# Propagation by count matrices: node values carried to the matmuls as two scaled float16 parts instead of three bfloat16 parts

A Trainium2 kernel in raw Bass, reviewed for correctness before it was run.

## The reference

~~~python
import numpy as np
import jax
import jax.numpy as jnp
def _softmax(x, axis=-1):
    return jax.nn.softmax(x, axis=axis)
def _gelu(x):
    return jax.nn.gelu(x, approximate=True)
def _silu(x):
    return jax.nn.silu(x)
def _sigmoid(x):
    return jax.nn.sigmoid(x)
def _layernorm(x, axis=-1, eps=1e-05):
    m = jnp.mean(x, axis=axis, keepdims=True)
    v = jnp.var(x, axis=axis, keepdims=True)
    return (x - m) / jnp.sqrt(v + eps)
def _scatter_add(tgt, idx, src, axis=0):
    return tgt.at[idx].add(src)
def _segment_sum(src, seg, n):
    return jax.ops.segment_sum(src, seg, n)
kernel_name = 'mk_gnn_preln_d2_gnn_r8_6e089a'
def setup_inputs(seed: int=0):
    np.random.seed(seed)
    _w = jnp.asarray
    def _rec_inputs():
        import jax
        import jax.numpy as jnp
        _gk = jax.random.key(seed)
        x = -0.0007083 + 1.001 * jax.random.normal(jax.random.fold_in(_gk, 1), (6250, 48), jnp.float32)
        src = jax.random.randint(jax.random.fold_in(_gk, 2), (200000,), 0, 6250, jnp.int32)
        dst = jax.random.randint(jax.random.fold_in(_gk, 3), (200000,), 0, 6250, jnp.int32)
        _o = jnp.argsort(dst, stable=True)
        src = src[_o]
        dst = dst[_o]
        edge_attr_40 = jax.random.uniform(jax.random.fold_in(_gk, 12), (200000, 40), jnp.float32, 0.0, 1)
        edge_weight = jax.random.uniform(jax.random.fold_in(_gk, 14), (200000,), jnp.float32, 0.0, 6.99999)
        node_type_119 = jax.random.randint(jax.random.fold_in(_gk, 15), (6250,), 0, 119, jnp.int32)
        node_vec = jax.random.uniform(jax.random.fold_in(_gk, 16), (6250,), jnp.float32, 0.0, 1.49999)
        return (x, src, dst, edge_attr_40, edge_weight, node_type_119, node_vec)
    x, src, dst, edge_attr_40, edge_weight, node_type_119, node_vec = _rec_inputs()
    def _L0_gnn_setup():
        import jax, jax.numpy as jnp
        import numpy as np
        CUTOFF = 6.0
        LN_EPS = 1e-05
        key = jax.random.key(seed)
        ks = jax.random.split(key, 16)
        N, E, H, R, NEL, G = (6250, 100000, 48, 40, 119, 32)
        inp = {'h': jax.random.normal(ks[0], (N, H), jnp.float32), 'edge_index': jax.random.randint(ks[1], (2, E), 0, N, jnp.int64), 'edge_attr': jax.random.uniform(ks[2], (E, R), jnp.float32), 'distances': jax.random.uniform(ks[3], (E,), jnp.float32) * 7.0, 'atom_z': jax.random.randint(ks[4], (N,), 0, NEL, jnp.int64), 'node_mult': jax.random.uniform(ks[5], (N,), jnp.float32) + 0.5, 'batch': jnp.zeros((N,), jnp.int64), 'W1': jax.random.normal(ks[6], (H, R), jnp.float32) / np.sqrt(R), 'b1': jax.random.normal(ks[7], (H,), jnp.float32) * 0.01, 'W2': jax.random.normal(ks[8], (H, H), jnp.float32) / np.sqrt(H), 'b2': jax.random.normal(ks[9], (H,), jnp.float32) * 0.01, 'emb': jax.random.normal(ks[10], (NEL, G), jnp.float32) * 0.01, 'adaptW': jax.random.normal(ks[11], (G, G), jnp.float32) * 0.01, 'gamma': jnp.ones((H,), jnp.float32), 'beta': jnp.zeros((H,), jnp.float32)}
        return inp
    _L0_gnn_all = _L0_gnn_setup()
    _L0_gnn_in = {k: v for k, v in _L0_gnn_all.items() if k in ('W1', 'b1', 'W2', 'b2', 'emb', 'adaptW', 'gamma', 'beta')}
    del _L0_gnn_all
    def _L1_gnn_setup():
        import jax, jax.numpy as jnp
        import numpy as np
        N = 12500
        E = 200000
        D = 48
        K = 5
        ALPHA = 0.8
        key = jax.random.key(seed)
        k1, k2 = jax.random.split(key)
        x = jax.random.normal(k1, (N, D), dtype=jnp.float32)
        edge_index = jax.random.randint(k2, (2, E), 0, N, dtype=jnp.int32)
        return {'x': x, 'edge_index': edge_index}
    _L1_gnn_all = _L1_gnn_setup()
    _L1_gnn_in = {k: v for k, v in _L1_gnn_all.items() if k in ()}
    del _L1_gnn_all
    return {'x': x, 'src': src, 'dst': dst, 'edge_attr_40': edge_attr_40, 'edge_weight': edge_weight, 'node_type_119': node_type_119, 'node_vec': node_vec, 'L0_gnn_W1': _L0_gnn_in['W1'], 'L0_gnn_b1': _L0_gnn_in['b1'], 'L0_gnn_W2': _L0_gnn_in['W2'], 'L0_gnn_b2': _L0_gnn_in['b2'], 'L0_gnn_emb': _L0_gnn_in['emb'], 'L0_gnn_adaptW': _L0_gnn_in['adaptW'], 'L0_gnn_gamma': _L0_gnn_in['gamma'], 'L0_gnn_beta': _L0_gnn_in['beta']}
def reference(x, src, dst, edge_attr_40, edge_weight, node_type_119, node_vec, L0_gnn_W1, L0_gnn_b1, L0_gnn_W2, L0_gnn_b2, L0_gnn_emb, L0_gnn_adaptW, L0_gnn_gamma, L0_gnn_beta):
    import jax
    import jax.numpy as jnp
    def _L0_gnn_ref(h, edge_index, edge_attr, distances, atom_z, node_mult, batch, W1, b1, W2, b2, emb, adaptW, gamma, beta):
        import jax, jax.numpy as jnp
        import numpy as np
        CUTOFF = 6.0
        LN_EPS = 1e-05
        src, dst = (edge_index[0], edge_index[1])
        N = h.shape[0]
        gate = jax.nn.silu(edge_attr @ W1.T + b1) @ W2.T + b2
        ei = emb[atom_z[src]]
        ej = emb[atom_z[dst]]
        adapt_logit = jnp.sum(ei * (ej @ adaptW.T), axis=-1, keepdims=True)
        gate = gate + adapt_logit
        cw = jnp.where(distances < CUTOFF, 0.5 * (jnp.cos(jnp.pi * distances / CUTOFF) + 1.0), 0.0)
        mj = node_mult[dst]
        msg = gate * h[dst] * (cw * mj)[:, None]
        agg = jax.ops.segment_sum(msg, src, num_segments=N)
        tot = jax.ops.segment_sum(mj, src, num_segments=N)
        agg = agg / jnp.clip(tot, 1e-08, None)[:, None]
        x = h + agg
        mu = jnp.mean(x, axis=-1, keepdims=True)
        var = jnp.mean(jnp.square(x - mu), axis=-1, keepdims=True)
        return (x - mu) / jnp.sqrt(var + LN_EPS) * gamma + beta
    def _L1_gnn_ref(x, edge_index):
        import jax, jax.numpy as jnp
        import numpy as np
        N = 12500
        E = 200000
        D = 48
        K = 5
        ALPHA = 0.8
        n = x.shape[0]
        loops = jnp.arange(n, dtype=edge_index.dtype)
        row = jnp.concatenate([edge_index[0], loops])
        col = jnp.concatenate([edge_index[1], loops])
        deg = jax.ops.segment_sum(jnp.ones(row.shape, x.dtype), col, num_segments=n)
        dinv = jnp.where(deg > 0, jax.lax.rsqrt(deg), jnp.zeros((), x.dtype))
        w = dinv[row] * dinv[col]
        def step(h, _):
            m = jax.ops.segment_sum(w[:, None] * h[row], col, num_segments=n)
            h = (1.0 - ALPHA) * m + ALPHA * x
            return (h, None)
        h, _ = jax.lax.scan(step, x, None, length=K)
        return h
    edge_index = jnp.stack([src, dst])
    batch0 = jnp.zeros((6250,), jnp.int32)
    h = jnp.maximum(_layernorm(x, axis=-1), 0.0)
    x = x + _L0_gnn_ref(h, edge_index, edge_attr_40, edge_weight, node_type_119, node_vec, batch0, L0_gnn_W1, L0_gnn_b1, L0_gnn_W2, L0_gnn_b2, L0_gnn_emb, L0_gnn_adaptW, L0_gnn_gamma, L0_gnn_beta)
    h = jnp.maximum(_layernorm(x, axis=-1), 0.0)
    x = x + _L1_gnn_ref(h, edge_index)
    return x
_drawn_inputs = setup_inputs
def setup_inputs(seed=0):
    import zlib
    import numpy as np
    out = dict(_drawn_inputs(seed))
    spreads = {'L0_gnn_gamma': (1.0, 0.2), 'L0_gnn_beta': (0.0, 0.1)}
    factors = {'edge_attr_40': 5.164,
     'edge_weight': 4.252,
     'node_vec': 5.912,
     'L0_gnn_b1': 185.517,
     'L0_gnn_b2': 64.0,
     'L0_gnn_emb': 64.0,
     'L0_gnn_adaptW': 64.0}
    for name, (base, spread) in spreads.items():
        noise = np.random.default_rng([zlib.crc32(name.encode()), seed]).standard_normal(out[name].shape)
        drawn = base * np.exp(spread * noise) if base else spread * noise
        out[name] = jnp.asarray(drawn.astype(out[name].dtype))
    for name, factor in factors.items():
        out[name] = (out[name] * factor).astype(out[name].dtype)
    return out
~~~

## The kernel before

This version passed the check below.

Parts that the change does not touch are left out, as marked.

~~~python
from contextlib import ExitStack
import concourse.bass as bass
from concourse import mybir
F32 = mybir.dt.float32
BF16 = mybir.dt.bfloat16
I32 = mybir.dt.int32
I16 = mybir.dt.int16
F16 = mybir.dt.float16
F8 = mybir.dt.float8e4
ALU = mybir.AluOpType
ACT = mybir.ActivationFunctionType
AX = mybir.AxisListType
P = 128
N = 6250
E = 200000
H = 48
R = 40
NEL = 119
G = 32
TE = 125
LO = N // TE
HT = 8
HE = HT * TE
BT = 2 * HT
NB = E // (BT * TE)
T = E // TE
GW = H + 1 + NEL
ACC_ROWS = 6400
NTAB = HT
K = 5
GN = 8
GT = 3
HG = 4
NG = HG * E // HE
QG = 7
FINE = 16
ALPHA = 0.8
CUTOFF = 6.0
LN_EPS = 1e-5
PI = 3.141592653589793
ROUND = 12582912.0
def build(nc, x, src, dst, edge_attr, edge_weight, node_type, node_vec, W1, b1, W2, b2, emb, adaptW,
          gamma, beta, out):
    node_tab = nc.dram_tensor("node_tab", (N, GW), F32).ap()
    node_parts = nc.dram_tensor("node_parts", (N + P, 3 * GW), BF16).ap()
    y_tab = nc.dram_tensor("y_tab", (N, H), F32).ap()
    logit_tab = nc.dram_tensor("logit_tab", (NEL, NEL), F32).ap()
    msg_acc = [nc.dram_tensor(f"msg_acc{i}", (ACC_ROWS, H + 1), F32).ap() for i in range(NTAB)]
    prop_acc = [nc.dram_tensor(f"prop_acc{i}", (ACC_ROWS, H), F32).ap() for i in range(NTAB)]
    src_rows = nc.dram_tensor("src_rows", (T, TE), I16).ap()
    dst_rows = nc.dram_tensor("dst_rows", (T, TE), I16).ap()
    hi_rows = nc.dram_tensor("hi_rows", (T, TE), BF16).ap()
    code_pairs = nc.dram_tensor("code_pairs", (E + GT * P, 2), F32).ap()
    first_edges = nc.dram_tensor("first_edges", (QG * P,), I32).ap()
    counts = nc.dram_tensor("counts", (TE + 1, NG * GN * LO // 2), I16).ap()
    sum_tab = nc.dram_tensor("sum_tab", (N, H + 1), F32).ap()
    with ExitStack() as ctx:
        def sb(name, shape, dt=F32):
            return ctx.enter_context(nc.sbuf_tensor(name, shape, dt))
        def sem(name):
            return ctx.enter_context(nc.semaphore(name))
# ... lines 62 to 92 left out
        stat = sb("stat", [TE, 4, LO])
        dinv = sb("dinv", [TE, LO])
        src_i = sb("src_i", [P, T], I32)
        dst_i = sb("dst_i", [P, T], I32)
# ... lines 97 to 106 left out
        def layer_norm(v, xin, y, sq):
            def bc(a):
                return a.unsqueeze(2).to_broadcast([TE, LO, H])
            link(v.tensor_reduce(stat[:, 0, :], xin, AX.X, ALU.add))
            link(v.tensor_scalar(stat[:, 1, :], stat[:, 0, :], 1.0 / H, None, ALU.mult))
            link(v.tensor_tensor(y, xin, bc(stat[:, 1, :]), ALU.subtract))
            link(v.tensor_tensor(sq, y, y, ALU.mult))
            link(v.tensor_reduce(stat[:, 2, :], sq, AX.X, ALU.add))
# ... lines 115 to 124 left out
        with ExitStack() as setup:
            def ssb(name, shape, dt=F32):
                return setup.enter_context(nc.sbuf_tensor(name, shape, dt))
# ... lines 128 to 155 left out
            ps_row = setup.enter_context(nc.psum_tensor("ps_row", [P, 2, 4, P], F32))
            ps_q = setup.enter_context(nc.psum_tensor("ps_q", [P, 512], F32))
            ps_l = setup.enter_context(nc.psum_tensor("ps_l", [P, 512], F32))
            ps_first = setup.enter_context(nc.psum_tensor("ps_first", [P, 4, 512], F32))
# ... lines 160 to 167 left out
            WEIGHTS = 12
            with nc.allow_non_contiguous_dma(reason="weights of a few KB, transposed once"), nc.Block() as block:
# ... lines 170 to 230 left out
                def _(a):
# ... lines 232 to 254 left out
                    a.activation(near[:, :], wt_c[:, :], ACT.Sin, bias=half_pi[0:TE, :],
                                 scale=-PI / CUTOFF).then_inc(sined, 1)
                    root(a, 1)
                    a.wait_ge(loaded_weights, 16 * WEIGHTS)
# ... lines 259 to 285 left out
                def _(v):
# ... lines 287 to 304 left out
                    link(v.tensor_copy(dst_c[:, :], dst_i[0:TE, :]))
                    link(v.tensor_scalar(near[:, :], src_c[:, :], (TE - 1) / 2, 1.0 / TE, ALU.subtract, ALU.mult))
                    link(v.tensor_scalar(lo_c[:, :], near[:, :], ROUND, ROUND, ALU.add, ALU.subtract))
                    link(v.scalar_tensor_tensor(hi_c[:, :], lo_c[:, :], -float(TE), src_c[:, :], ALU.mult, ALU.add))
                    v.sem_inc(cols_ready, 1)
# ... lines 310 to 322 left out
                    for c in range(QG + 1):
                        link(v.tensor_scalar(below[:, :].rearrange("p (a b) -> p a b", a=4), ps_first[:, :, 0:T // 4],
                                             group_node[:, c:c + 1], 0.0, ALU.is_lt, ALU.add,
                                             accum_out=tiles_below[:, c:c + 1]))
                    link(v.tensor_scalar(tile_at[:, :], tiles_below[:, :], 1.0, 0.0, ALU.subtract, ALU.max))
                    link(v.tensor_copy(tile_at_i[:, :], tile_at[:, :]))
                    v.sem_inc(tile_known, 1)
# ... lines 330 to 333 left out
                    v.tensor_scalar(window_col[:, :], ps_l[:, 128:128 + NB], part_idx[:, :], None, ALU.add)
                    link(v.tensor_tensor(window_f[:, 1, :], window_f[:, 1, :], window_f[:, 0, :], ALU.subtract))
                    link(v.tensor_reduce(window_f[:, 0, 0:1], window_f[:, 1, :], AX.X, ALU.max))
                    link(v.tensor_scalar(flags[0:1, 2:3], window_f[:, 0, 0:1], float(P), None, ALU.is_ge))
# ... lines 338 to 344 left out
                    v.sem_inc(first_known, 1)
                    link(v.tensor_tensor(below[:, 0:QG], first_at[:, 1:QG + 1], first_at[:, 0:QG], ALU.subtract))
                    link(v.tensor_reduce(tiles_below[:, 0:1], below[:, 0:QG], AX.X, ALU.max))
                    link(v.tensor_scalar(flags[:, 1:2], tiles_below[:, 0:1], float(GT * P), None, ALU.is_gt))
# ... lines 349 to 366 left out
        with ExitStack() as splitting:
            part = [splitting.enter_context(nc.sbuf_tensor(f"part{k}", [TE, LO, GW], BF16)) for k in range(3)]
            part_ready, parts_out = sem("part_ready"), sem("parts_out")
            with nc.Block() as block:
                @block.sync
                def _(sp):
                    sp.dma_start(node_parts[N:N + P, :], zeros[:, 0:3 * GW // 2].bitcast(BF16)).then_inc(parts_out, 16)
                    for k in range(3):
                        sp.wait_ge(part_ready, k + 1)
                        sp.dma_start(node_parts[0:N, GW * k:GW * k + GW].rearrange("(j p) f -> p j f", p=TE),
                                     part[k][:, :, :]).then_inc(parts_out, 16)
                    sp.wait_ge(parts_out, 16 * 4)
                @block.vector
                def _(v):
                    for k in range(3):
                        v.tensor_copy(part[k][:, :, :], rows[:, :, :]).then_inc(part_ready, 1)
                        v.wait_ge(part_ready, k + 1)
                        if k < 2:
                            link(v.tensor_tensor(rows[:, :, :], rows[:, :, :], part[k][:, :, :], ALU.subtract))
        def cols(a, h, parts=TE):
            return a[0:parts, bass.ds(h * HT, HT)]
        def bc(a):
            return a.unsqueeze(2).to_broadcast([TE, LO, H])
        def branches(flag_at, usual, other):
            with nc.Block() as block:
                for name, part in (("sync", block.sync), ("gpsimd", block.gpsimd), ("tensor", block.tensor),
                                   ("scalar", block.scalar), ("vector", block.vector)):
                    def program(eng, name=name):
# ... lines 395 to 399 left out
                        with eng.Else():
                            other[name](eng)
                    part(program)
        sp_passed, pe_passed = sem("sp_passed"), sem("pe_passed")
        env = locals()
        branches(flag_i[0:1, 0:1], layer1_windows(nc, env), layer1_edges(nc, env))
        with ExitStack() as nodes:
            tabs = nodes.enter_context(nc.sbuf_tensor("tabs", [TE, 2, LO * (H + 1)], F32))
            summed = nodes.enter_context(nc.sbuf_tensor("summed", [TE, LO * (H + 1)], F32))
            agg = nodes.enter_context(nc.sbuf_tensor("agg", [TE, LO, H + 1], F32))
            work = nodes.enter_context(nc.sbuf_tensor("work", [TE, LO, H], F32))
            sq1 = nodes.enter_context(nc.sbuf_tensor("sq1", [TE, LO, H], F32))
            last_row = nodes.enter_context(nc.sbuf_tensor("last_row", [TE, LO, LO], F8))
            last_row_f = nodes.enter_context(nc.sbuf_tensor("last_row_f", [TE, LO, LO], F32))
            biggest = nodes.enter_context(nc.sbuf_tensor("biggest", [TE, 1], F32))
            ps_flag = nodes.enter_context(nc.psum_tensor("ps_flag", [P, 512], F32))
# ... lines 416 to 418 left out
            with nc.Block() as block:
# ... lines 420 to 444 left out
                def _(v):
# ... lines 446 to 457 left out
                    v.wait_ge(root_done, roots[0])
                    link(v.reciprocal(dinv[:, :], stat[:, 1, :]))
                    for i in range(NTAB):
                        v.wait_ge(tabs_in[i % 2], 16 * (i // 2 + 1))
# ... lines 462 to 482 left out
def layer1_windows(nc, env):
# ... lines 484 to 491 left out
    def sb(name, shape, dt=F32):
        return mine.enter_context(nc.sbuf_tensor(name, shape, dt))
    def psum(name, shape):
        return mine.enter_context(nc.psum_tensor(name, shape, F32))
# ... lines 496 to 517 left out
    hi_iota = sb("hi_iota", [P, TE, HG * GT], BF16)
    code_iota = sb("code_iota", [P, GN * LO], F16)
    hi_hot = sb("hi_hot", [P, 2, TE + 1, HG * GT], BF16)
    code_hot = sb("code_hot", [P, 2, HG * GT, GN * LO], BF16)
# ... lines 522 to 525 left out
    RB = 3
    assert HG == 4
    def ps_bank(k):
        return ps_mlp if k == 2 else ps_count
    loads = [sem("w_loads_even"), sem("w_loads_odd")]
    pairs_in = [sem("w_pairs_in_even"), sem("w_pairs_in_odd")]
# ... lines 532 to 539 left out
    NH = 2 * NB
    ADDS = 16 * HT // 2
    LOADS = 16 * 5
    LINKS = 2
    def sync(sp):
        def load(b, par, first):
# ... lines 546 to 553 left out
            for keys, rows_dram, parts in ((src_keys, src_rows, TE), (hi_keys, hi_rows, TE), (dst_keys, dst_rows, P)):
                sp.dma_start(keys[:, par, :], rows_dram[bass.ds(h * HT, HT), :].rearrange("t e -> (t e)")
                             .partition_broadcast(parts)).then_inc(loads[par], 16)
            at = sp.value_load(window_row[0:1, bass.ds(b, 1)], min_val=0, max_val=N - 1)
            sp.dma_start(window[:, par, :, :].rearrange("p k f -> p (k f)"), node_parts[bass.ds(at, P), :]
                         ).then_inc(loads[par], 16)
            if not first:
                sp.wait_ge(code_ready, h - 1)
                sp.sem_inc(passed, 1)
            for k in range(HG):
                at = sp.value_load(first_row[0:1, bass.ds(h * HG + k, 1)], min_val=0, max_val=E)
                sp.dma_start(pair_in[:, par, k, :, :].rearrange("p i c -> p (i c)"),
                             code_pairs[bass.ds(at, GT * P), :].rearrange("(p i) c -> p (i c)", p=P)
                             ).then_inc(pairs_in[par], 16)
        load(0, 0, True)
# ... lines 569 to 685 left out
    def scalar(a):
# ... lines 687 to 697 left out
        def gates(b, par):
# ... lines 699 to 701 left out
            for i in range(HT):
                m = a.activation(gate[:, par, i, :], ps_gate[0:TE, H * i:H * i + H], ACT.Identity,
                                 bias=adapt_cw[:, par, i:i + 1], scale=cw_c[:, bass.ds(h * HT + i, 1)])
            m.then_inc(gate_sb, 1)
        def combined(b, par):
# ... lines 707 to 749 left out
    def vector(v):
# ... lines 751 to 754 left out
        link(v.tensor_scalar(target[:, :, :].rearrange("p a i -> p (a i)"), zeros[:, 0:2 * HT], trash[:, :], None,
                             ALU.add))
        link(v.tensor_scalar(src_less[:, :], src_c[:, :], trash[0:TE, :], None, ALU.subtract))
        def edge_columns(b, par):
            v.wait_ge(loads[par], LOADS * b + LOADS)
# ... lines 760 to 763 left out
        def half(b, par, first):
            h = 2 * b + par
            n = [0]
            def inner(ins):
                n[0] += 1
                ins.then_inc(dve_half, 1)
                v.wait_ge(dve_half, h * LINKS + n[0])
            if not first:
                v.wait_ge(sum_mm, h - 1)
# ... lines 773 to 783 left out
            v.wait_ge(z_read, h + 1)
            inner(v.scalar_tensor_tensor(firsts[:, par, :], count[:, par, :], 1.0, cols(src_less, h), ALU.is_equal,
                                         ALU.mult))
            if not first:
# ... lines 788 to 792 left out
            for i in range(HT):
                m = v.scalar_tensor_tensor(junk_z[:, i, :], free_idx[0:TE, 0:NEL], ztype[:, par, i:i + 1],
                                           ps_row[0:TE, i // RB, GW * (i % RB) + H + 1:GW * (i % RB + 1)],
                                           ALU.is_equal, ALU.mult, accum_out=adapt[:, par, i:i + 1])
            inner(m)
            v.tensor_tensor(adapt_cw[:, par, :], adapt[:, par, :], cols(cw_c, h), ALU.mult).then_inc(adapt_ready, 1)
            if par == 0 or not isinstance(b, int) or b + 1 < NB:
                edge_columns(b + par, 1 - par)
            v.wait_ge(pairs_in[par], 16 * HG * b + 16 * HG)
            v.tensor_tensor(code_in[:, par, :, :], pair_in[:, par, :, :, 0],
                            group_code[:, bass.ds(h * HG, HG)].unsqueeze(2).to_broadcast([P, HG, GT]), ALU.subtract)
            v.tensor_copy(hi_in[:, par, :, :], pair_in[:, par, :, :, 1]).then_inc(code_ready, 1)
            v.wait_ge(code_ready, h + 1)
# ... lines 806 to 820 left out
            m.then_inc(msg_ready, 1)
            assert n[0] == LINKS
        edge_columns(0, 0)
        half(0, 0, True)
# ... lines 825 to 830 left out
    mine.close()
    return {"sync": sync, "gpsimd": gpsimd, "tensor": tensor, "scalar": scalar, "vector": vector}
def layer1_edges(nc, env):
    sem, link, cols, sp_passed = (env[k] for k in ("sem", "link", "cols", "sp_passed"))
# ... lines 835 to 840 left out
    def sb(name, shape, dt=F32):
        return mine.enter_context(nc.sbuf_tensor(name, shape, dt))
# ... lines 843 to 863 left out
    ps_attr = mine.enter_context(nc.psum_tensor("g_ps_attr", [P, 512], F32))
    ps_hid = mine.enter_context(nc.psum_tensor("g_ps_hid", [P, 512], F32))
    ps_gate = mine.enter_context(nc.psum_tensor("g_ps_gate", [P, 2, 512], F32))
    ps_z = mine.enter_context(nc.psum_tensor("g_ps_z", [P, 2, 512], F32))
    ps_sum = mine.enter_context(nc.psum_tensor("g_ps_sum", [P, 2, 512], F32))
# ... lines 869 to 878 left out
    NH = 2 * NB
    ADDS = 16 * HT // 2
    LINKS = 3
# ... lines 882 to 1011 left out
    def vector(v):
        v.memset(hid[2 * H:2 * H + 1, :, :], 1.0)
        v.memset(sums[:, :, :, :], 0.0)
        link(v.tensor_scalar(target[:, :, :].rearrange("p a i -> p (a i)"), zeros[:, 0:2 * HT], trash[:, :], None, ALU.add))
        link(v.tensor_scalar(src_less[:, :], src_c[:, :], trash[0:TE, :], None, ALU.subtract))
        def half(h, par, first, b):
            n = [0]
            def inner(ins):
                n[0] += 1
                ins.then_inc(dve_half, 1)
                v.wait_ge(dve_half, h * LINKS + n[0])
            v.wait_ge(loads[par], 48 * b + 48)
            if not first:
# ... lines 1025 to 1034 left out
            v.wait_ge(same_ready, h + 1)
            inner(v.scalar_tensor_tensor(firsts[:, par, :], count[:, par, :], 1.0, cols(src_less, h), ALU.is_equal,
                                         ALU.mult))
            if not first:
# ... lines 1039 to 1050 left out
            for i in range(HT):
                m = v.scalar_tensor_tensor(junk_z[:, i, :], free_idx[0:TE, 0:NEL], ztype[:, par, i:i + 1],
                                           gat[0:TE, par, i, H + 1:GW], ALU.is_equal, ALU.mult,
                                           accum_out=adapt[:, par, i:i + 1])
            inner(m)
            v.wait_ge(gate_mm, h + 1)
            for i in range(HT):
# ... lines 1058 to 1061 left out
            v.tensor_copy(msg[:, par, :, H:H + 1], gat[0:TE, par, :, H:H + 1])
            inner(v.tensor_tensor(msg[:, par, :, 0:H], raw[:, :, :],
                                  cols(cw_c, h).unsqueeze(2).to_broadcast([TE, HT, H]), ALU.mult))
            v.sem_inc(msg_ready, 1)
            assert n[0] == LINKS
        half(0, 0, True, 0)
        half(1, 1, True, 0)
# ... lines 1069 to 1071 left out
    mine.close()
    return {"sync": sync, "gpsimd": gpsimd, "tensor": tensor, "scalar": scalar, "vector": vector}
def propagate_edges(nc, env):
    (sem, root, link, bc, cols) = (env[k] for k in ("sem", "root", "link", "bc", "cols"))
    (dst_c, dst_rows, src_i, prop_acc, y_tab, zeros, tri, trash, xn, hn, dinv, stat, out) = (
        env[k] for k in ("dst_c", "dst_rows", "src_i", "prop_acc", "y_tab", "zeros", "tri", "trash", "xn",
                         "hn", "dinv", "stat", "out"))
    NH = 2 * NB
    QT = HT // 4
    mine = ExitStack()
    def sb(name, shape, dt=F32):
        return mine.enter_context(nc.sbuf_tensor(name, shape, dt))
# ... lines 1084 to 1089 left out
    ps_sum = mine.enter_context(nc.psum_tensor("e_ps_sum", [P, 2, 512], F32))
    yn = mine.enter_context(nc.sbuf_tensor("yn_e", [TE, LO, H], F32))
    acc = mine.enter_context(nc.sbuf_tensor("acc_e", [TE, LO, H], F32))
    tabs = mine.enter_context(nc.sbuf_tensor("tabs_e", [TE, 2, LO, H], F32))
# ... lines 1094 to 1098 left out
    tabs_in, tab_read = [sem("p_tabs_even"), sem("p_tabs_odd")], sem("p_tab_read")
    y_ready, y_stored, rezeroed, node_step, first_ready, stored, out_ready = (
        sem("y_ready"), sem("y_stored"), sem("rezeroed"), sem("node_step"), sem("first_ready"), sem("stored"),
        sem("out_ready"))
    NODE = 5
    def sync(sp):
# ... lines 1105 to 1116 left out
        def between(s):
# ... lines 1118 to 1133 left out
            sp.sem_inc(env["sp_passed"], 1)
            sp.dma_start(y_tab.rearrange("(j p) f -> p j f", p=TE), yn[:, :, :]).then_inc(y_stored, 16)
            sp.wait_ge(rezeroed, (s + 1) * (16 * NTAB))
            sp.wait_ge(y_stored, s * 16 + 32)
            sp.sem_inc(env["sp_passed"], 1)
        sp.wait_ge(y_ready, 1)
        sp.dma_start(y_tab.rearrange("(j p) f -> p j f", p=TE), yn[:, :, :]).then_inc(y_stored, 16)
        edges(0)
        between(0)
        with sp.Fori(1, K + 1) as s:
            edges(s)
            between(s)
        sp.wait_ge(out_ready, 1)
        sp.dma_start(out.rearrange("(j p) f -> p j f", p=TE), xn[:, :, :]).then_inc(stored, 16)
        sp.wait_ge(stored, 16)
# ... lines 1149 to 1174 left out
                        p.indirect_dma_start(prop_acc[i], bass.IndirectOffsetOnAxis(ap=target[:, par, i:i + 1], axis=0),
                                             sums_y[:, par, i, :], None, compute_op=ALU.add
                                             ).then_inc(added[q], 16)
            gather(0, 0, True)
            gather(1, 1, True)
            scatter(0, 0, True)
            with p.Fori(1, NB) as b:
                gather(2 * b, 0, False)
                scatter(2 * b - 1, 1, False)
                gather(2 * b + 1, 1, False)
                scatter(2 * b, 0, False)
            scatter(NH - 1, 1, False)
        edges(0)
        with p.Fori(1, K + 1) as s:
            edges(s)
    def tensor(t):
        def edges(s):
            def combine(h, par, b, first):
                g = s * NH + h
                t.wait_ge(same_ready, g + 1)
                for q in range(4):
                    t.wait_ge(gathered[par][q], (s * NB + b + 1) * (16 * QT))
                if not first:
                    t.wait_ge(sum_sb, g)
                for i in range(HT):
                    m = t.matmul(ps_sum[0:TE, par, H * i:H * (i + 1)], same[:, par, i, :], gat_y[0:TE, par, i, :],
                                 start=True, stop=True)
                m.then_inc(sum_mm, 1)
            combine(0, 0, 0, True)
            combine(1, 1, 0, True)
            with t.Fori(1, NB) as b:
                combine(2 * b, 0, b, False)
                combine(2 * b + 1, 1, b, False)
        t.sem_inc(sum_sb, 1)
        edges(0)
        with t.Fori(1, K + 1) as s:
            edges(s)
    def scalar(a):
        def edges(s):
            def back(h, par):
                a.wait_ge(sum_mm, s * NH + h + 1)
                a.wait_ge(target_ready, s * NH + h + 1)
                a.activation(sums_y[0:TE, par, :, :], ps_sum[0:TE, par, 0:HT * H]
                             .rearrange("p (i f) -> p i f", f=H), ACT.Copy).then_inc(sum_sb, 1)
            with a.Fori(0, NB) as b:
                back(2 * b, 0)
                back(2 * b + 1, 1)
        edges(0)
        root(a, 5)
        with a.Fori(1, K + 1) as s:
            edges(s)
    def vector(v):
        def edges(s):
            def half(h, par, first):
                g = s * NH + h
                v.wait_ge(keys[par], (s * NH + (h - par)) * 8 + 16)
                if not first:
                    v.wait_ge(sum_mm, g - 1)
                for i in range(HT):
                    m = v.scalar_tensor_tensor(same[:, par, i, :], key_rows[:, par, TE * i:TE * i + TE],
                                               dst_c[:, bass.ds(h * HT + i, 1)], tri[0:TE, :], ALU.is_equal,
                                               ALU.mult, accum_out=count[:, par, i:i + 1])
                m.then_inc(same_ready, 1)
                v.wait_ge(same_ready, g + 1)
                v.scalar_tensor_tensor(firsts[:, par, :], count[:, par, :], 1.0, cols(dst_less, h), ALU.is_equal,
                                       ALU.mult).then_inc(first_ready, 1)
                v.wait_ge(first_ready, g + 1)
                if not first:
                    for q in range(4):
                        v.wait_ge(added[q], (g - 1) * (16 * QT))
                v.tensor_scalar(target[0:TE, par, :], firsts[:, par, :], trash[0:TE, :], None, ALU.add
                                ).then_inc(target_ready, 1)
            half(0, 0, True)
            half(1, 1, True)
            with v.Fori(1, NB) as b:
                half(2 * b, 0, False)
                half(2 * b + 1, 1, False)
        def collect(s):
            for i in range(NTAB):
                v.wait_ge(tabs_in[i % 2], s * (16 * NTAB // 2) + 16 * (i // 2 + 1))
                if i == 0:
                    m = v.tensor_copy(acc[:, :, :], tabs[:, 0, :, :])
                else:
                    v.wait_ge(tab_read, s * NTAB + i)
                    m = v.tensor_tensor(acc[:, :, :], acc[:, :, :], tabs[:, i % 2, :, :], ALU.add)
                m.then_inc(tab_read, 1)
            v.wait_ge(tab_read, s * NTAB + NTAB)
        v.memset(sums_y[:, :, :, :], 0.0)
        link(v.tensor_scalar(target[:, :, :].rearrange("p a i -> p (a i)"), zeros[:, 0:2 * HT], trash[:, :], None,
                             ALU.add))
        link(v.tensor_scalar(dst_less[:, :], dst_c[:, :], trash[0:TE, :], None, ALU.subtract))
        v.memset(yn[:, :, :], 1.0).then_inc(y_ready, 1)
        edges(0)
        collect(0)
        link(v.tensor_scalar(stat[:, 0, :].unsqueeze(2), acc[:, :, 0:1], 1.0, None, ALU.add))
        v.sem_inc(env["root_asked"], 1)
        v.wait_ge(env["root_done"], 5)
        link(v.reciprocal(dinv[:, :], stat[:, 1, :]))
        v.wait_ge(y_stored, 16)
        v.tensor_tensor(yn[:, :, :], hn[:, :, :], bc(dinv[:, :]), ALU.mult).then_inc(y_ready, 1)
        with v.Fori(1, K + 1) as s:
            edges(s)
            collect(s)
            n = [0]
            def step(ins):
                n[0] += 1
                ins.then_inc(node_step, 1)
                v.wait_ge(node_step, (s - 1) * NODE + n[0])
            step(v.tensor_tensor(acc[:, :, :], acc[:, :, :], yn[:, :, :], ALU.add))
            step(v.tensor_tensor(acc[:, :, :], acc[:, :, :], bc(dinv[:, :]), ALU.mult))
            step(v.tensor_scalar(acc[:, :, :], acc[:, :, :], 1.0 - ALPHA, None, ALU.mult))
            step(v.scalar_tensor_tensor(acc[:, :, :], hn[:, :, :], ALPHA, acc[:, :, :], ALU.mult, ALU.add))
            v.wait_ge(y_stored, s * 16 + 16)
            step(v.tensor_tensor(yn[:, :, :], acc[:, :, :], bc(dinv[:, :]), ALU.mult))
            v.sem_inc(y_ready, 1)
            assert n[0] == NODE
        v.tensor_tensor(xn[:, :, :], xn[:, :, :], acc[:, :, :], ALU.add).then_inc(out_ready, 1)
    mine.close()
    return {"sync": sync, "gpsimd": gpsimd, "tensor": tensor, "scalar": scalar, "vector": vector}
def propagate_counts(nc, env):
    sem, link, bc = env["sem"], env["link"], env["bc"]
    counts, xn, hn, dinv, out = (env[k] for k in ("counts", "xn", "hn", "dinv", "out"))
    mine = ExitStack()
    def sb(name, shape, dt=F32):
        return mine.enter_context(nc.sbuf_tensor(name, shape, dt))
    RING = 5
    PARTS = ((0, 3), (3, 5))
    IT = LO // RING
    CH = TE * LO
    chunk = sb("chunk", [TE, RING, TE, LO], F8)
    y3 = sb("y3", [TE, 2, LO, 3 * H], BF16)
    yn = sb("yn", [TE, LO, H])
    more = sb("more", [TE, LO, H])
    scale = sb("scale", [TE, 2, LO])
    t1, t2 = sb("t1", [TE, 3, H]), sb("t2", [TE, 3, H])
    ps = mine.enter_context(nc.psum_tensor("ps_prop", [P, RING, 512], F32))
    chunk_in = [sem(f"chunk_in{i}") for i in range(RING)]
    chunk_mm, ps_read, y_ready, c_step, out_ready, out_stored = (
        sem("chunk_mm"), sem("ps_read"), sem("c_y_ready"), sem("c_step"), sem("c_out_ready"), sem("c_out_stored"))
    NP = len(PARTS) * IT
    LINKS, LAST_LINKS = 8, 3
    def sync(sp):
        def load(step, it, first):
            for i in range(RING):
                if not first:
                    sp.wait_ge(chunk_mm, (step * IT + it - 1) * RING + i + 1)
                    sp.sem_inc(env["sp_passed"], 1)
                sp.dma_start(chunk[:, i, :, :].rearrange("p m j -> p (m j)").bitcast(I16),
                             counts[0:TE, bass.ds(it * (RING * CH // 2) + i * (CH // 2), CH // 2)]
                             ).then_inc(chunk_in[i], 16)
        load(0, 0, True)
        with sp.Fori(1, IT) as it:
            load(0, it, False)
        with sp.Fori(1, K) as step:
            with sp.Fori(0, IT) as it:
                load(step, it, False)
        sp.wait_ge(out_ready, NP)
        sp.dma_start(out.rearrange("(j p) f -> p j f", p=TE), yn[:, :, :]).then_inc(out_stored, 16)
        sp.wait_ge(out_stored, 16)
    def tensor(t):
        def chunks(step, par, it, first, start):
            n = step * IT + it
            for i in range(RING):
                part = 0 if i < PARTS[0][1] else 1
                t.wait_ge(chunk_in[i], n * 16 + 16)
                if not first:
                    t.wait_ge(ps_read, (n - 1) * 2 + part + 1)
                t.sem_inc(env["pe_passed"], 1)
                for j in range(LO):
                    if start and i == 0 and j % RING in (PARTS[0][0], PARTS[1][0]):
                        t.wait_ge(y_ready, step * NP + j // RING * 2 + (j % RING > 0) + 1)
                        t.sem_inc(env["pe_passed"], 1)
                    m = t.matmul(ps[0:TE, i, 0:3 * H], chunk[:, i, :, j], y3[:, par, j, :], start=(j == 0),
                                 stop=(j == LO - 1))
                m.then_inc(chunk_mm, 1)
        def one_step(step, par, first):
            chunks(step, par, 0, first, True)
            with t.Fori(1, IT) as it:
                chunks(step, par, it, False, False)
        one_step(0, 0, True)
        with t.Fori(0, (K - 1) // 2) as pair:
            one_step(2 * pair + 1, 1, False)
            one_step(2 * pair + 2, 0, False)
    def vector(v):
        def split(par, q, n, link_to):
            at = bass.ds(q, n)
            hi, mid, lo = (y3[:, par, at, H * k:H * k + H] for k in range(3))
            link_to(v.tensor_copy(hi, yn[:, at, :]))
            link_to(v.tensor_tensor(t1[:, 0:n, :], yn[:, at, :], hi, ALU.subtract))
            link_to(v.tensor_copy(mid, t1[:, 0:n, :]))
            link_to(v.tensor_tensor(t2[:, 0:n, :], t1[:, 0:n, :], mid, ALU.subtract))
            return v.tensor_copy(lo, t2[:, 0:n, :])
        def parts(step, par, it, last):
            for part, (a, b) in enumerate(PARTS):
                n, count = b - a, [0]
                number = (step * IT + it) * 2 + part
                q = it * RING + a
                at = bass.ds(q, n)
                def inner(ins):
                    count[0] += 1
                    ins.then_inc(c_step, 1)
                    v.wait_ge(c_step, (K - 1) * NP * LINKS + (it * 2 + part) * LAST_LINKS + count[0] if last
                              else number * LINKS + count[0])
                v.wait_ge(chunk_mm, (step * IT + it) * RING + b)
                inner(v.tensor_tensor(t1[:, 0:n, :], ps[0:TE, a:b, 0:H], yn[:, at, :], ALU.add))
                inner(v.tensor_tensor(t2[:, 0:n, :], ps[0:TE, a:b, H:2 * H], t1[:, 0:n, :], ALU.add))
                v.tensor_tensor(t1[:, 0:n, :], ps[0:TE, a:b, 2 * H:3 * H], t2[:, 0:n, :], ALU.add).then_inc(ps_read, 1)
                v.wait_ge(ps_read, number + 1)
                inner(v.tensor_tensor(t2[:, 0:n, :], t1[:, 0:n, :],
                                      scale[:, int(last), at].unsqueeze(2).to_broadcast([TE, n, H]), ALU.mult))
                if last:
                    v.tensor_tensor(yn[:, at, :], t2[:, 0:n, :], more[:, at, :], ALU.add).then_inc(out_ready, 1)
                    assert count[0] == LAST_LINKS
                else:
                    inner(v.tensor_tensor(yn[:, at, :], t2[:, 0:n, :], more[:, at, :], ALU.add))
                    split(1 - par, q, n, inner).then_inc(y_ready, 1)
                    v.wait_ge(y_ready, (step + 1) * NP + it * 2 + part + 1)
                    assert count[0] == LINKS
        link(v.tensor_tensor(scale[:, 0, :], dinv[:, :], dinv[:, :], ALU.mult))
        link(v.tensor_scalar(scale[:, 0, :], scale[:, 0, :], 1.0 - ALPHA, None, ALU.mult))
        link(v.tensor_scalar(scale[:, 1, :], dinv[:, :], 1.0 - ALPHA, None, ALU.mult))
        link(v.tensor_tensor(yn[:, :, :], hn[:, :, :], bc(dinv[:, :]), ALU.mult))
        for it in range(IT):
            for a, b in PARTS:
                split(0, RING * it + a, b - a, link).then_inc(y_ready, 1)
                v.wait_ge(y_ready, it * 2 + (a > 0) + 1)
        link(v.tensor_scalar(more[:, :, :], yn[:, :, :], ALPHA, None, ALU.mult))
        def one_step(step, par):
            with v.Fori(0, IT) as it:
                parts(step, par, it, False)
        with v.Fori(0, (K - 1) // 2) as pair:
            one_step(2 * pair, 0)
            one_step(2 * pair + 1, 1)
        link(v.scalar_tensor_tensor(more[:, :, :], hn[:, :, :], ALPHA, xn[:, :, :], ALU.mult, ALU.add))
        with v.Fori(0, IT) as it:
            parts(K - 1, 0, it, True)
    def scalar(a):
        pass
    def gpsimd(p):
        pass
    mine.close()
    return {"sync": sync, "gpsimd": gpsimd, "tensor": tensor, "scalar": scalar, "vector": vector}
_INS = ['x', 'src', 'dst', 'edge_attr_40', 'edge_weight', 'node_type_119', 'node_vec', 'L0_gnn_W1', 'L0_gnn_b1',
        'L0_gnn_W2', 'L0_gnn_b2', 'L0_gnn_emb', 'L0_gnn_adaptW', 'L0_gnn_gamma', 'L0_gnn_beta']
_OUTS = [((N, H), 'float32')]
def kernel(**inputs):
    import numpy as _np
    import concourse.bacc as _bacc
    from concourse import mybir as _mybir
    from concourse.bass_utils import run_bass_kernel_spmd as _run
    nc = _bacc.Bacc("TRN2", target_bir_lowering=False, num_devices=1)
    arrays, args = {}, []
    for name in _INS:
        a = _np.ascontiguousarray(inputs[name])
        arrays[f"in_{name}_dram"] = a
        args.append(nc.dram_tensor(f"in_{name}_dram", a.shape, _mybir.dt.from_np(a.dtype), kind="ExternalInput").ap())
    for i, (shape, dtype) in enumerate(_OUTS):
        dt = _mybir.dt.from_np(_np.dtype(dtype))
        args.append(nc.dram_tensor(f"out_{i}_dram", shape, dt, kind="ExternalOutput").ap())
    build(nc, *args)
    r = _run(nc, [arrays], core_ids=[0])
    got = tuple(r.results[0][f"out_{i}_dram"] for i in range(len(_OUTS)))
    return got[0]
~~~

## The change

The dense propagation path multiplies an fp8 matrix of edge counts by the node values, which must be split into 16-bit parts to keep near-fp32 accuracy. This version keeps the values scaled by 16, stores a float16 high part and a float16 residual scaled by 1024, and recombines them with one fused multiply-add out of PSUM. Each matmul streams 96 columns instead of 144, and each node part needs fewer dependent vector steps. The factor of 16 stays in the iterate until the last step, where it is folded into the final scale.

~~~diff
--- before.py
+++ after.py
@@ -1301,9 +1301,10 @@
     PARTS = ((0, 3), (3, 5))
     IT = LO // RING
     CH = TE * LO
     chunk = sb("chunk", [TE, RING, TE, LO], F8)
-    y3 = sb("y3", [TE, 2, LO, 3 * H], BF16)
+    HI, LOW = 16.0, 1024.0
+    y_parts = sb("y_parts", [TE, 2, LO, 2 * H], F16)
     yn = sb("yn", [TE, LO, H])
     more = sb("more", [TE, LO, H])
     scale = sb("scale", [TE, 2, LO])
     t1, t2 = sb("t1", [TE, 3, H]), sb("t2", [TE, 3, H])
@@ -1311,9 +1312,9 @@
     chunk_in = [sem(f"chunk_in{i}") for i in range(RING)]
     chunk_mm, ps_read, y_ready, c_step, out_ready, out_stored = (
         sem("chunk_mm"), sem("ps_read"), sem("c_y_ready"), sem("c_step"), sem("c_out_ready"), sem("c_out_stored"))
     NP = len(PARTS) * IT
-    LINKS, LAST_LINKS = 8, 3
+    LINKS, LAST_LINKS = 5, 2
     def sync(sp):
         def load(step, it, first):
             for i in range(RING):
                 if not first:
@@ -1343,9 +1344,9 @@
                 for j in range(LO):
                     if start and i == 0 and j % RING in (PARTS[0][0], PARTS[1][0]):
                         t.wait_ge(y_ready, step * NP + j // RING * 2 + (j % RING > 0) + 1)
                         t.sem_inc(env["pe_passed"], 1)
-                    m = t.matmul(ps[0:TE, i, 0:3 * H], chunk[:, i, :, j], y3[:, par, j, :], start=(j == 0),
+                    m = t.matmul(ps[0:TE, i, 0:2 * H], chunk[:, i, :, j], y_parts[:, par, j, :], start=(j == 0),
                                  stop=(j == LO - 1))
                 m.then_inc(chunk_mm, 1)
         def one_step(step, par, first):
             chunks(step, par, 0, first, True)
@@ -1357,14 +1358,12 @@
             one_step(2 * pair + 2, 0, False)
     def vector(v):
         def split(par, q, n, link_to):
             at = bass.ds(q, n)
-            hi, mid, lo = (y3[:, par, at, H * k:H * k + H] for k in range(3))
+            hi, lo = (y_parts[:, par, at, H * k:H * k + H] for k in range(2))
             link_to(v.tensor_copy(hi, yn[:, at, :]))
             link_to(v.tensor_tensor(t1[:, 0:n, :], yn[:, at, :], hi, ALU.subtract))
-            link_to(v.tensor_copy(mid, t1[:, 0:n, :]))
-            link_to(v.tensor_tensor(t2[:, 0:n, :], t1[:, 0:n, :], mid, ALU.subtract))
-            return v.tensor_copy(lo, t2[:, 0:n, :])
+            return v.tensor_scalar(lo, t1[:, 0:n, :], LOW, None, ALU.mult)
         def parts(step, par, it, last):
             for part, (a, b) in enumerate(PARTS):
                 n, count = b - a, [0]
                 number = (step * IT + it) * 2 + part
@@ -1376,25 +1375,27 @@
                     v.wait_ge(c_step, (K - 1) * NP * LINKS + (it * 2 + part) * LAST_LINKS + count[0] if last
                               else number * LINKS + count[0])
                 v.wait_ge(chunk_mm, (step * IT + it) * RING + b)
                 inner(v.tensor_tensor(t1[:, 0:n, :], ps[0:TE, a:b, 0:H], yn[:, at, :], ALU.add))
-                inner(v.tensor_tensor(t2[:, 0:n, :], ps[0:TE, a:b, H:2 * H], t1[:, 0:n, :], ALU.add))
-                v.tensor_tensor(t1[:, 0:n, :], ps[0:TE, a:b, 2 * H:3 * H], t2[:, 0:n, :], ALU.add).then_inc(ps_read, 1)
+                v.scalar_tensor_tensor(t2[:, 0:n, :], ps[0:TE, a:b, H:2 * H], 1.0 / LOW, t1[:, 0:n, :], ALU.mult, ALU.add
+                                       ).then_inc(ps_read, 1)
                 v.wait_ge(ps_read, number + 1)
-                inner(v.tensor_tensor(t2[:, 0:n, :], t1[:, 0:n, :],
+                inner(v.tensor_tensor(t1[:, 0:n, :], t2[:, 0:n, :],
                                       scale[:, int(last), at].unsqueeze(2).to_broadcast([TE, n, H]), ALU.mult))
                 if last:
-                    v.tensor_tensor(yn[:, at, :], t2[:, 0:n, :], more[:, at, :], ALU.add).then_inc(out_ready, 1)
+                    v.tensor_tensor(yn[:, at, :], t1[:, 0:n, :], more[:, at, :], ALU.add).then_inc(out_ready, 1)
+                    v.wait_ge(out_ready, it * 2 + part + 1)
                     assert count[0] == LAST_LINKS
                 else:
-                    inner(v.tensor_tensor(yn[:, at, :], t2[:, 0:n, :], more[:, at, :], ALU.add))
+                    inner(v.tensor_tensor(yn[:, at, :], t1[:, 0:n, :], more[:, at, :], ALU.add))
                     split(1 - par, q, n, inner).then_inc(y_ready, 1)
                     v.wait_ge(y_ready, (step + 1) * NP + it * 2 + part + 1)
                     assert count[0] == LINKS
         link(v.tensor_tensor(scale[:, 0, :], dinv[:, :], dinv[:, :], ALU.mult))
         link(v.tensor_scalar(scale[:, 0, :], scale[:, 0, :], 1.0 - ALPHA, None, ALU.mult))
-        link(v.tensor_scalar(scale[:, 1, :], dinv[:, :], 1.0 - ALPHA, None, ALU.mult))
+        link(v.tensor_scalar(scale[:, 1, :], dinv[:, :], (1.0 - ALPHA) / HI, None, ALU.mult))
         link(v.tensor_tensor(yn[:, :, :], hn[:, :, :], bc(dinv[:, :]), ALU.mult))
+        link(v.tensor_scalar(yn[:, :, :], yn[:, :, :], HI, None, ALU.mult))
         for it in range(IT):
             for a, b in PARTS:
                 split(0, RING * it + a, b - a, link).then_inc(y_ready, 1)
                 v.wait_ge(y_ready, it * 2 + (a > 0) + 1)
~~~

## The check

The check is the build for the chip, then a run in the instruction-level simulator with its race detector on. The run must end, and the outputs must be finite and agree with the reference within bounds. The ways it can end:

A. it passes
B. a data race: two accesses to the same memory (SBUF, PSUM or DRAM) that nothing orders, a PSUM bank conflict among them
C. a semaphore race: a wait that different increments can meet, or an increment or clear that is not ordered with a wait and can change what the wait sees
D. deadlock or hang: instructions wait on each other for ever, whether the build finds the cycle, the simulator stops, or the run times out
E. NaN or inf turns up in an output or on the way
F. wrong values: finite, but they differ from the reference by more than the check allows
G. a read of memory that was never written or still holds another tile's data, or an access out of bounds
H. the build refuses the kernel: no space, an operand or instruction that the hardware rules do not allow, or a check of the builder such as low-precision accumulation
I. the chip stops the program with an error

## The review, before the run

**Scaling algebra.** `yn` starts as `hn*dinv` and is multiplied by `HI`. `more = ALPHA*yn` is taken after that, so it carries the 16 as well. `scale[:, 0, :]` stays `0.2*dinv²`, which preserves the factor from step to step. `scale[:, 1, :]` is `(1.0 - ALPHA) / HI * dinv`, and the last `more` is the unscaled `ALPHA*hn + xn`. The output therefore comes out unscaled. The self loop `ps + yn` adds two terms that both carry 16. `1.0 / LOW` undoes the residual's 1024.

**float16 range.** `hn` is a rectified layer norm over 48 values, so it is below about 6.9, and `dinv` is at most 1. Hence `yn` is below about 111, and later iterates stay of that order. The residual is at most half an ulp, and times 1024 it is at most about half of `yn`. Nothing nears 65504. Two 11-bit parts give about 22 bits. If float16 subnormals were flushed in the matmul, the loss per neighbour would be below 2^-14/16, about 4e-6. Values are safe.

**c_step counts.** A normal part calls `inner` for the PSUM add, the scale, the `yn` write, the high copy and the subtract. That is 5 and matches `LINKS`. A last part calls it for the PSUM add and the scale, which is 2 and matches `LAST_LINKS`. The base `(K - 1) * NP * LINKS` is 4·20·5 = 400, exactly what the four normal steps produce. The Python asserts guard the per-part counts.

**t1 and t2.** `t1` is written, then read by `scalar_tensor_tensor`. It is rewritten only after `v.wait_ge(ps_read, number + 1)`. `t2` is read by the scale, which is an `inner`. In a normal part the last reader of `t1` is the `lo` write, followed by the `y_ready` wait. In a last part the final add now reads `t1`, which the next part overwrites first. The new `v.wait_ge(out_ready, it * 2 + part + 1)` orders that. The values run 1 to 20 against one increment per part. Only vector increments `out_ready`, and sync waits for `NP` = 20.

**PSUM.** The first read (columns 0:H) is waited on through `inner`. The second read carries `ps_read`. The tensor engine's reuse of banks 0–2 or 3–4 waits for `(n - 1) * 2 + part + 1`, so both reads precede any rewrite. There are still two `ps_read` increments per trip. The read side waits for `chunk_mm` through bank `b - 1`. Each matmul writes 96 fp32 columns of one bank, with `start=(j == 0)`. The fused op takes only one tensor from PSUM.

**y_parts.** The high part is complete before `lo` is issued, and `lo` carries `y_ready`. The tensor waits are `step * NP + j // RING * 2 + ...`, unchanged against 20 increments per step. Writing buffer `1 - par` in step s follows a `chunk_mm` value of step s, so the matmuls of step s-1 that read that buffer are done. Buffer 0 is filled in the setup and buffer 1 in step 0, so no read meets unwritten bytes.

**Setup.** The in-place `yn * HI` is a full-overlap elementwise op under `link`, like the existing in-place op on `scale[:, 0, :]`. The body of `link` is not shown. The two propagation branches already had different link counts, so one more link and fewer in `split` should not matter.

**Space and shapes.** `y_parts` needs 19200 bytes per partition against 28800 before. Slices `H*k:H*k+H` for k in 0 and 1 fit in `2 * H`. No use of `y3` remains. Fused and scalar ops with three-dimensional patterns are already used elsewhere in the kernel.

**Least trusted place.** The matmul now pairs an fp8 stationary operand with a float16 moving operand, where the old one paired fp8 with bfloat16. Neither is fp32 and the old mixed-width pair was accepted, so a refusal is unlikely. No visible line shows this exact pair in use.

Chances: A 90%, B 2%, C 1%, D 1%, E 1%, F 2%, G 0.5%, H 2%, I 0.5%.

Forecast: A

## The result

The version passed the check.

## An earlier try

An earlier version of this change failed with a data race:

~~~text
RaceCondition: Single-core race (core 0)
WRITE(t1) without proper synchronization with prior op READ(t1) which is DVE instruction #10798, but this WRITE is only synchronized with DVE instructions through #10797.
Prior Instruction I-7479 : DVE TensorTensor out=[dt.float32@yn_set:R[DVE_tmp_7454][[2400, 125], [1, 144]]] in=[dt.float32@t1_set:[[144, 125], [1, 144]], dt.float32@more_set:R[DVE_tmp_7480][[2400, 125], [1, 144]]] op=AluOpType.add  update:S[c_out_ready]++1
Current Instruction I-7485 : DVE TensorTensor out=[dt.float32@t1_set:[[144, 125], [1, 96]]] in=[dt.float32@ps_prop_set+1536:[[2560, 125], [512, 2], [1, 48]], dt.float32@yn_set:R[DVE_tmp_7492][[2400, 125], [1, 96]]] op=AluOpType.add  update:S[c_step]++1
~~~

From that version to this one:

~~~diff
--- before.py
+++ after.py
@@ -1377,18 +1377,19 @@
                 v.wait_ge(chunk_mm, (step * IT + it) * RING + b)
                 inner(v.tensor_tensor(t1[:, 0:n, :], ps[0:TE, a:b, 0:H], yn[:, at, :], ALU.add))
                 v.scalar_tensor_tensor(t2[:, 0:n, :], ps[0:TE, a:b, H:2 * H], 1.0 / LOW, t1[:, 0:n, :], ALU.mult, ALU.add
                                        ).then_inc(ps_read, 1)
                 v.wait_ge(ps_read, number + 1)
                 inner(v.tensor_tensor(t1[:, 0:n, :], t2[:, 0:n, :],
                                       scale[:, int(last), at].unsqueeze(2).to_broadcast([TE, n, H]), ALU.mult))
                 if last:
                     v.tensor_tensor(yn[:, at, :], t1[:, 0:n, :], more[:, at, :], ALU.add).then_inc(out_ready, 1)
+                    v.wait_ge(out_ready, it * 2 + part + 1)
                     assert count[0] == LAST_LINKS
                 else:
                     inner(v.tensor_tensor(yn[:, at, :], t1[:, 0:n, :], more[:, at, :], ALU.add))
                     split(1 - par, q, n, inner).then_inc(y_ready, 1)
                     v.wait_ge(y_ready, (step + 1) * NP + it * 2 + part + 1)
                     assert count[0] == LINKS
         link(v.tensor_tensor(scale[:, 0, :], dinv[:, :], dinv[:, :], ALU.mult))
         link(v.tensor_scalar(scale[:, 0, :], scale[:, 0, :], 1.0 - ALPHA, None, ALU.mult))
         link(v.tensor_scalar(scale[:, 1, :], dinv[:, :], (1.0 - ALPHA) / HI, None, ALU.mult))
~~~

## Which parts matter

Each of these was run through the same check:

- the change without its part at lines 1380 to 1389 (from `inner(v.tensor_tensor(t2[:, 0:n, :], ps[0:TE, a:b, H:2 * H], t1[:, 0:n`) of the kernel before: was refused by the build ("AssertionError:  /   line 398, in program: usual[name](eng) /   line 1406, in vector: one_step(2 * pair, 0)")

## Why

**The scratch tile `t1` in the last step.** This is the riskiest place, and the earlier try decides it. The final add of a last part now reads `t1`: `v.tensor_tensor(yn[:, at, :], t1[:, 0:n, :], more[:, at, :], ALU.add).then_inc(out_ready, 1)`. The next part begins by writing `t1` from `ps[0:TE, a:b, 0:H]` and `yn`.

The wait on the scale step, inside `inner`, reaches only the instruction before that add. The earlier try stopped there: "WRITE(t1) without proper synchronization with prior op READ(t1) which is DVE instruction #10798, but this WRITE is only synchronized with DVE instructions through #10797". Its operands identify the parts. The prior add covers 144 columns, which is three groups of `H`. The write covers two groups from `ps_prop_set+1536`, which is bank 3, so it belongs to the second part of a trip.

The cure is `v.wait_ge(out_ready, it * 2 + part + 1)`. Each last part increments `out_ready` once, so the waits run from 1 to 20 over ten trips of two parts, and only the vector engine increments it. That line is the whole difference between the failing and the passing version.

The kernel before needed no such wait because its last add read `t2`. The next part wrote `t1` first and waited for it through `c_step`. That wait also covered the older add before `t2` was written again. This reading rests on the detector's "through" wording; it was not isolated by a run.

**Counts of `c_step`.** A normal part has five `inner` calls: the PSUM add, the scale, the `yn` write, and two in `split`. The last part has two. The base `(K - 1) * NP * LINKS` is 4·20·5 = 400, so the last step continues where the fourth ended.

The run with the old lines 1380 to 1389 put back fits this. Those lines give three calls in a normal part, the unchanged PSUM add before them gives one, the new `split` adds two, and 6 is not `LINKS` = 5. The build stopped with an `AssertionError` at `one_step(2 * pair, 0)`, which agrees with `assert count[0] == LINKS`. That run shows that the lines and the constants belong together; it shows nothing about values or ordering.

**PSUM reads.** There are now two reads per part. The first is waited on through `inner`, and the second carries `ps_read`. The tensor engine's `t.wait_ge(ps_read, (n - 1) * 2 + part + 1)` therefore covers both before a bank is rewritten. The fused read takes one operand from PSUM and one from SBUF. The page "PSUM — Partial Sum Buffer" says that a second PSUM input would be read as zeros on the chip.

**The buffers of `y_parts`.** Step s writes half `1 - par` only after a `chunk_mm` value of step s, and the tensor engine issued the matmuls of step s-1 that read that half earlier. `y_ready` is still incremented 20 times in the setup and in each step but the last, and the last instruction of `split` carries it.

**Scaling.** The factor 16 enters once by `HI`, and `more` is taken after it. `scale[:, 0, :]` keeps it, and `(1.0 - ALPHA) / HI` removes it in the last step, where the new `more` is unscaled. Leaving `/ HI` out would make the propagated term 16 times too large (not run).

**Not settled.** No run drops `HI` or `LOW`, so nothing shown says whether either is needed for accuracy. The size of the remaining error is not shown, only that the check accepts it.

## On a chip

A simulator pass leaves open how the array multiplies an fp8 stationary operand by a float16 moving operand, and what it does with subnormal float16 residuals; nothing shown measures either. The page "VectorE: DVE Perf Modes" measures stale data on same-engine read-after-write without a semaphore, but it gives no measurement for a write after a read, so the harm of the earlier race on silicon is also open.

## The review in hindsight

The forecast was right, and the step that decided it was the paragraph on `t1` and `t2`: "In a last part the final add now reads `t1`, which the next part overwrites first." It matched that hazard to the new wait on `out_ready` and counted the values 1 to 20. The earlier try raced at exactly that pair of instructions, so without the wait the check found a race there, and with it the check passed.

The count of `c_step` was also worked out with numbers, and the refused run agrees with it.

Naming the fp8 and float16 pair as the least trusted place was fair from the lines shown, and the build accepted it. The review did not ask why the kernel before could do without the `out_ready` wait on the vector engine. Answering that would have shown that the swap of `t1` and `t2` created the need.

## What to carry to other kernels

When a chain of steps over two scratch tiles loses a link, the tile that the last unwaited instruction reads may change. Compare that tile with those the next round writes before a wait covers that instruction; the earlier try raced on exactly this, and one wait on the reader's own semaphore cured it. When the number of linked instructions changes, recount every constant in the wait formulas together with the body, and assert the count at build time: the run with mixed old and new lines was stopped that way.
